# A change to a kernel

A Trainium2 kernel in Tile for eight cores. Each change is traced through the code before it is run; then its result is given, and at the end why.

## The inputs

From the reference program:

~~~python
kernel_name = 'mk_hybrid_d1_jaxref_r8_8b4b0c'
~~~

The reference program's inputs, by name, type and shape, before any split over the cores:

~~~text
L0_attn_a_query: bfloat16 [4, 512, 256]
L0_attn_a_key: bfloat16 [2, 256, 256]
L0_attn_a_value: bfloat16 [2, 256, 256]
L0_attn_a_Wqkv: bfloat16 [768, 256]
L0_attn_a_Wproj: bfloat16 [256, 256]
L0_attn_a_bproj: bfloat16 [256]
L0_attn_b_Wq: bfloat16 [256, 2048]
L0_attn_b_Wk: bfloat16 [256, 2048]
L0_attn_b_Wv: bfloat16 [256, 2048]
L0_attn_b_Wb: bfloat16 [256, 16]
L0_attn_b_bb: bfloat16 [16]
L0_attn_b_Wg: bfloat16 [256, 2048]
L0_attn_b_Wo: bfloat16 [2048, 256]
L0_attn_b_qconv_w: bfloat16 [2048, 4]
L0_attn_b_qconv_b: bfloat16 [2048]
L0_attn_b_kconv_w: bfloat16 [2048, 4]
L0_attn_b_kconv_b: bfloat16 [2048]
L0_attn_b_qn_w: bfloat16 [128]
L0_attn_b_qn_b: bfloat16 [128]
L0_attn_b_kn_w: bfloat16 [128]
L0_attn_b_kn_b: bfloat16 [128]
L0_ffn_w1: bfloat16 [256, 256]
L0_ffn_w3: bfloat16 [256, 256]
L0_ffn_w2: bfloat16 [256, 256]
L0_ffn_wr: bfloat16 [8, 256]
~~~

## The kernel

This version passes the check below. Parts that the changes do not touch are left out, as marked.

~~~python
import numpy as np
import ml_dtypes
from concourse import mybir, bass
from concourse.libnrt import PhysicalAddress, get_dma_mask_from_physical, logical_to_physical_core_id
from concourse.kernels.custom_comms.operand import DstId, remote_transfer
BF = mybir.dt.bfloat16
F32 = mybir.dt.float32
ACT = mybir.ActivationFunctionType
ALU = mybir.AluOpType
# ... lines 10 to 15 stand in the diff
        "L0_attn_b_Wk": (None, "hbm"),
        "L0_attn_b_Wv": (None, "hbm"),
        "L0_attn_b_Wg": (None, "hbm"),
        "L0_attn_b_Wo": ("hbm", None),
        "L0_attn_b_Wb": (None, "hbm"),
        "L0_attn_b_bb": ("hbm",),
        "L0_attn_b_qconv_w": ("hbm", None),
        "L0_attn_b_qconv_b": ("hbm",),
# ... lines 24 to 26 left out
def p2p(cc, tc, sem, plan, waits):
    for arm in tc.SwitchCoreId([mybir.EngineType.Pool], n=512):
# ... lines 29 to 34 left out
        else:
            taken = 0
            transfers = []
            for d, src, dst, n_eng in sends:
# ... lines 39 to 41 left out
                assert len(mine) == n_eng
                mask = sum(1 << e for e in mine)
                taken |= mask
                pa = PhysicalAddress.from_phys(pd)
                assert pa.rid == arm.pa.rid
                transfers.append(remote_transfer(
                    dst_ids=[DstId(rid=pa.rid, pnc=pa.pnc)], dma_engine_mask=mask,
                    remote_sem=sem.sem, src=src, dst=dst))
# ... lines 50 to 53 left out
def kernel(tc, ins, outs):
# ... lines 55 to 58 left out
    V, S, G, T = nc.vector, nc.scalar, nc.gpsimd, nc.tensor
# ... lines 60 to 80 left out
    es = contextlib.ExitStack()
    with es:
        cst = es.enter_context(tc.sbuf_pool(name="cst", bufs=1))
        wk = es.enter_context(tc.sbuf_pool(name="wk", bufs=2))
        esa = contextlib.ExitStack()
        pa_ = esa.enter_context(tc.sbuf_pool(name="pa", bufs=1))
# ... lines 87 to 89 left out
        def load_x(b, eng):
            eng.dma_start(out=xall[:, 2 * b:2 * b + 2, :],
                          in_=x[b, bass.ds(half * 256, 256), :].rearrange("(q p) d -> p q d", p=128))
        for a, eng in ((0, nc.scalar), (1, nc.sync)):
            eng.dma_start(out=wraw[:, a, :], in_=wqkv_d[2 * a:2 * a + 2, bass.ds(bq * 48, 48), :])
        for b in range(4):
            load_x(b, nc.scalar if b % 2 == 0 else nc.sync)
        ident = cst.tile([128, 128], BF, name="ident")
        G.memset(ident[:], 1.0)
        G.affine_select(out=ident[:], in_=ident[:], pattern=[[1, 128]], compare_op=ALU.is_equal, fill=0.0, base=0, channel_multiplier=-1)
        def load(name, shape, src, dt=BF, eng=None):
            t = cst.tile(shape, dt, name=name)
# ... lines 102 to 104 left out
        for nm, key in (("wproj", "L0_attn_a_Wproj"), ("w1", "L0_ffn_w1"), ("w3", "L0_ffn_w3"), ("w2", "L0_ffn_w2")):
# ... lines 106 to 116 left out
        xown = load("xown", [128, 2, 256], x.rearrange("b s d -> (b s) d")[bass.ds(pid * 256, 256), :].rearrange("(q p) d -> p q d", p=128))
        bproj = load("bproj", [128, 256], ins["L0_attn_a_bproj"][:].unsqueeze(0).broadcast_to([128, 256]))
        flags = load("flags", [128, 2], c_flag[bass.ds(pid, 1), :].broadcast_to([128, 2]), F32)
# ... lines 120 to 135 left out
        recv = cst.tile([128, 2, 512], BF, name="recv")
        kout = cst.tile([128, 8, 512], BF, name="kout")
        kvo = [pa_.tile([128, 2, 392], BF, name=f"kvo{i}") for i in range(2)]
        kvp = [pa_.tile([128, 2, 392], BF, name=f"kvp{i}") for i in range(2)]
        zeros = cst.tile([128, 272], BF, name="zeros")
        V.memset(zeros[:], 0.0)
        neghalf = cst.tile([128, 16], F32, name="neghalf")
        V.memset(neghalf[:], -0.5)
        epst = cst.tile([128, 1], F32, name="epst")
        V.memset(epst[:], EPS)
        onesb = cst.tile([128, 1], BF, name="onesb")
# ... lines 147 to 151 left out
        cc = es.enter_context(tc.collective(
            replica_groups=GROUPS, sems=8,
            shared_outs=[pall1[:], pall2[:], xrows[:], xT[:], recv[:], kout[:]] + [t[:] for t in kvp]))
        s_p1, s_xr, s_xt, s_rc, s_p2, s_out, s_k0, s_k1 = cc.sems
        def layernorm(src, n, dst, pool, tag):
            P = src(0).shape[0]
            st = pool.tile([P, n, 6], F32, name=tag + "_st")
            mv = pool.tile([P, n, 2], F32, name=tag + "_mv")
            rs = pool.tile([P, n, 1], F32, name=tag + "_rs")
            for i in range(n):
                V.bn_stats(out=st[:, i, :], in_=src(i))
                V.bn_aggr(out=mv[:, i, :], in_=st[:, i, :])
            V.tensor_scalar(out=rs[:], in0=mv[:, :, 1:2], scalar1=EPS, scalar2=None, op0=ALU.add)
            G.tensor_tensor(out=rs[:], in0=rs[:], in1=neghalf[:P, 0:n].unsqueeze(2), op=ALU.pow)
            for i in range(n):
                V.tensor_scalar(out=dst(i), in0=src(i), scalar1=mv[:, i, 0:1], scalar2=rs[:, i, :],
                                op0=ALU.subtract, op1=ALU.mult)
# ... lines 169 to 175 left out
        def kv_tile(b, own, n):
            t = (kvo if own else kvp)[b // 2][:, b % 2, :]
            return t[:, 128 * n:128 * n + 128], t[:, 256 + 68 * n:324 + 68 * n].rearrange("p (j e) -> p j e", e=17)
        for b in range(4):
            for n in range(2):
                G.memset(kv_tile(b, True, n)[1][:, :, 16:17], 1.0)
        ctxn = cst.tile([128, 2, 256], BF, name="ctxn")
        ctxT = cst.tile([128, 2, 256], BF, name="ctxT")
        x1 = cst.tile([128, 2, 256], F32, name="x1")
        QM = {}
        wT = {}
        esq = contextlib.ExitStack()
        psa = esq.enter_context(tc.psum_pool(name="psa", bufs=1))
        def tb(shape, dt=F32):
            return psa.tile(list(shape), dt, name="tb", bufs=2)
        esm = contextlib.ExitStack()
        esm.enter_context(tc.manual_schedule(engines={mybir.EngineType.PE, mybir.EngineType.Activation, mybir.EngineType.DVE, mybir.EngineType.Pool}))
        rden = cst.tile([128, 4, 2, 4, 1], F32, name="rden")
        cpb = [psa.tile([128, 2, 2, 4, 17], F32, name=f"cps{i}") for i in range(2)]
# ... lines 195 to 199 left out
        wsum = wk.tile([96, 2, 1], F32, name="wsum")
        V.reduce_sum(out=wsum[:], in_=wraw[:], axis=AX.X)
        V.tensor_scalar(out=wsum[:], in0=wsum[:], scalar1=1.0 / 256, scalar2=None, op0=ALU.mult)
        wcen = pa_.tile([96, 2, 256], BF, name="wcen")
        for a in range(2):
            V.tensor_scalar(out=wcen[:, a, :], in0=wraw[:, a, :], scalar1=wsum[:, a, :], scalar2=None, op0=ALU.subtract)
        pt = tb((128, 2, 192), BF)
        for a in range(2):
            for k in range(2):
                T.transpose(pt[:, k, 96 * a:96 * a + 96], wcen[:, a, 128 * k:128 * k + 128], ident[:96, :96])
        wqkvT = pa_.tile([128, 2, 192], BF, name="wqkvT")
        for c in range(3):
            V.tensor_copy(out=wqkvT[:, :, 64 * c:64 * c + 64].rearrange("p k (j e) -> p k j e", e=16),
                          in_=pt[:].rearrange("p k (j r) -> p k j r", r=48)[:, :, :, 16 * c:16 * c + 16])
        RS, XP = {}, {}
        def prep_x(b):
            pt = tb((128, 2, 2, 128), BF)
            for i in range(2):
                for k in range(2):
                    T.transpose(pt[:, k, i, :], xall[:, 2 * b + i, 128 * k:128 * k + 128], ident[:])
            XP[b] = pt
        def prep_stats(b):
            st = wk.tile([128, 2, 6], F32, name="lna_st")
            mv = wk.tile([128, 2, 2], F32, name="lna_mv")
            rs = wk.tile([128, 2, 1], F32, name="lna_rs", bufs=4)
            for i in range(2):
                V.bn_stats(out=st[:, i, :], in_=xall[:, 2 * b + i, :])
            for i in range(2):
                V.bn_aggr(out=mv[:, i, :], in_=st[:, i, :])
            V.tensor_scalar(out=rs[:], in0=mv[:, :, 1:2], scalar1=EPS, scalar2=None, op0=ALU.add)
            G.tensor_tensor(out=rs[:], in0=rs[:], in1=neghalf[:, 0:2].unsqueeze(2), op=ALU.pow)
            RS[b] = rs
        def prep_xg(b):
            xg = wk.tile([128, 2, 256], BF, name="xg")
            V.tensor_copy(out=xg[:], in_=XP[b][:].rearrange("p k i t -> p k (i t)"))
            XP[b] = xg
        def prep_qkv(b):
            xg, qk = XP[b], qkt[b % 2]
            pk = tb((128, 2, 192))
# ... lines 239 to 241 left out
            r4 = RS[b][:].unsqueeze(3).broadcast_to([128, 2, 4, 16])
            def src(c):
                return pk[:, :, 64 * c:64 * c + 64].rearrange("p i (j e) -> p i j e", e=16)
            for c in range(2):
                V.tensor_tensor(out=qk[:, 2 * c:2 * c + 2, :].rearrange("p i (j f) -> p i j f", f=32)[:, :, :, 0:16],
                                in0=src(c), in1=r4, op=ALU.mult)
            for i in range(2):
                V.tensor_tensor(out=kv_tile(b, True, i)[1][:, :, 0:16], in0=src(2)[:, i], in1=r4[:, i], op=ALU.mult)
        def prep_t(b):
            pt = tb((128, 4, 128), BF)
            for i in range(4):
                T.transpose(pt[:, i, :], qkt[b % 2][:, i, :], ident[:])
            V.tensor_copy(out=kvo[b // 2][:, b % 2, 0:256], in_=pt[:, 2:4, :].rearrange("p i t -> p (i t)"))
            qs = wk.tile([128, 256], BF, name="qsa")
            V.tensor_copy(out=qs[:], in_=pt[:, 0:2, :].rearrange("p i t -> p (i t)"))
            QM[b] = pa_.tile([128, 4, 256], BF, name=f"QM{b}")
            for j in range(4):
                V.tensor_scalar(out=QM[b][:, j, :], in0=qs[:], scalar1=hmask[:, j:j + 1], scalar2=None, op0=ALU.mult)
        CPS = [cpb[b // 2][:, b % 2] for b in range(4)]
        PE = {}
        units = [(b, own, n) for own in (True, False) for b in range(4) for n in range(2)]
        def u_scores(u):
            b, own, n = units[u]
            ps = psa.tile([128, 4, 256], F32, name="sps", bufs=2)
            for jp in range(2):
                T.matmul(ps[:, 2 * jp:2 * jp + 2, :], kv_tile(b, own, n)[0], QM[b][:, 2 * jp:2 * jp + 2, :], start=True, stop=True)
            pe = wk.tile([128, 4, 256], BF, name="pexp", bufs=3)
            S.activation(out=pe[:], in_=ps[:], func=ACT.Exp, scale=0.25)
            PE[u] = pe
        def u_values(u):
            b, own, n = units[u]
            for j in range(4):
                for q in range(2):
                    T.matmul(CPS[b][:, q, j, :], PE[u][:, j, 128 * q:128 * q + 128], kv_tile(b, own, n)[1][:, j, :],
                             start=False, stop=(not own and n == 1), skip_group_check=True)
        def normalise(b, cps):
# ... lines 278 to 283 stand in the diff
                T.transpose(pt[:, q, :], ctxn[:, q, 128 * k:128 * k + 128], ident[:])
            V.tensor_copy(out=ctxT[:, k, :], in_=pt[:].rearrange("p q t -> p (q t)"))
        def small_weight(nm, alloc, copy):
            pt = alloc((128, 2, 256), BF)
            for k in range(2):
                for o in range(2):
                    T.transpose(pt[:, k, 128 * o:128 * o + 128], wsmall[nm][:, o, 128 * k:128 * k + 128], ident[:])
            wT[nm] = cst.tile([128, 2, 256], BF, name=nm + "T")
            copy(out=wT[nm][:], in_=pt[:])
        def router_weight(alloc, copy):
            pt = alloc((128, 2, 8), BF)
            for k in range(2):
                T.transpose(pt[:, k, :], wr_raw[:, 128 * k:128 * k + 128], ident[:8, :8])
            copy(out=wrT[:], in_=pt[:])
# ... lines 298 to 301 left out
        diag = cst.tile([128, 2, 8, 4, 128], BF, name="diag")
        def constants_b():
            nvf = cst.tile([128, 4], F32, name="nvf")
            G.tensor_copy(out=nvf[:], in_=nv[:])
            vec = cst.tile([128, 4], F32, name="vec")
            G.tensor_tensor(out=vec[:, 0:1], in0=nvf[:, 0:1], in1=nvf[:, 2:3], op=ALU.mult)
            G.tensor_tensor(out=vec[:, 1:2], in0=nvf[:, 2:3], in1=nvf[:, 1:2], op=ALU.mult)
            G.tensor_tensor(out=vec[:, 2:3], in0=nvf[:, 0:1], in1=nvf[:, 3:4], op=ALU.mult)
            pw = cst.tile([128, 128], F32, name="pw")
            G.tensor_scalar(out=pw[:], in0=projm, scalar1=vec[:, 0:1], scalar2=None, op0=ALU.mult)
            gvb = cst.tile([128, 128], F32, name="gvb")
            G.tensor_copy(out=gvb[:], in_=vec[:, 1:2].broadcast_to([128, 128]))
            bqb = cst.tile([128, 128], F32, name="bqb")
            G.tensor_copy(out=bqb[:], in_=nvf[:, 1:2].broadcast_to([128, 128]))
            def m(pcm, i):
                if i == 0:
                    T.matmul(pcm[:, 0:128], projm, pw[:], start=True, stop=True)
                elif i == 1:
                    T.matmul(pcm[:, 128:256], gvb[:], projm, start=True, stop=True)
                else:
                    T.matmul(pcm[:, 256:257], projm, vec[:, 2:3], start=True, stop=True)
                    T.matmul(pcm[:, 257:258], bqb[:], nvf[:, 3:4], start=True, stop=True)
            return nvf, m
        def constants_c(nvf, pcm):
            cms = cst.tile([128, 258], F32, name="cms")
            S.copy(out=cms[:], in_=pcm[:, 0:258])
            cadd = cst.tile([128, 2], F32, name="cadd")
            G.tensor_scalar(out=cadd[:], in0=cms[:, 256:258], scalar1=1.0 / 128, scalar2=None, op0=ALU.mult)
            G.tensor_scalar(out=cmat[:], in0=cms[:, 0:128], scalar1=cadd[:, 0:1], scalar2=None, op0=ALU.add)
            for h in range(4):
# ... lines 332 to 341 stand in the diff
                lambda r: [(r ^ 1, kvo[i][:].rearrange("p b c -> p (b c)"), kvp[i][:].rearrange("p b c -> p (b c)"), 8)],
                lambda r: None)
        for b in range(2):
            prep_x(b)
            prep_stats(b)
            prep_xg(b)
        clear(4)
# ... lines 349 to 355 left out
        for b in range(4):
# ... lines 357 to 369 left out
            if b == 2:
                cc.wait_inc(s_k0, 8, acquire=[kvp[0][:]])
                send_kv(1, s_k1)
                cwf = cst.tile([128, 2, 8, 4], F32, name="cwf")
                G.tensor_copy(out=cwf[:], in_=cw[:])
                G.tensor_copy(out=cbf[:], in_=cb[:])
                cc.wait_inc(s_k1, 8, acquire=[kvp[1][:]])
                nvf, cmm = constants_b()
            if b < 3:
                u_values(2 * b + 1)
        for u in range(7, 16):
            if u + 1 < 16:
                u_scores(u + 1)
# ... lines 383 to 399 stand in the diff
        qx = pb.tile([128, 8, 512], BF, name="qs")
        gx = pb.tile([128, 8, 512], BF, name="gs")
        vx = pb.tile([128, 4, 1024], BF, name="vs")
        ya = [pb.tile([128, 4, 128], BF, name=f"ya{g}") for g in range(2)]
# ... lines 404 to 448 stand in the diff
            dl = wk.tile([128, 2, 1], F32, name="dl")
# ... lines 450 to 484 stand in the diff
            return py
        def xmov(k):
            return xT[:, :, k, :]
        def gate(h):
            pg = bank()
# ... lines 490 to 501 stand in the diff
        def stage_p(c):
            h, i = tiles[c]
# ... lines 504 to 512 stand in the diff
                       (r ^ 1, xflat, xT[:, r % 2, :, :].rearrange("p k t -> p (k t)"), 8)],
# ... lines 514 to 551 stand in the diff
                T.matmul(pgf[:, h, :], bw["Wg"][:, k, 128 * h:128 * h + 128], xfix[:, k, :], start=k == 0, stop=k == 1)
        S.activation(out=gx[:, :, 0:8], in_=pgf[:], func=ACT.Silu)
        pz = bank((128, 4, 8))
        for n in range(4):
            for k in range(2):
                T.matmul(pz[:, n, :], xT[:, n // 2, k, 128 * (n % 2):128 * (n % 2) + 128], wb[:, k, :], start=k == 0, stop=k == 1)
# ... lines 558 to 568 stand in the diff
            sqs[c] = sq
        def stage_s(c):
            h, i = tiles[c]
            for j, t in ((0, dsts[i][:, h, :]), (1, sqs[c][:])):
                for n in range(4):
                    T.matmul(stat[:, n, h, i, j:j + 1], t[:, 128 * n:128 * n + 128], onesb[:], start=True, stop=True)
        mean = pb.tile([128, 4, 8, 2], F32, name="mean")
        var = pb.tile([128, 4, 8, 2], F32, name="var")
        sgm = pb.tile([128, 4, 8, 2], F32, name="sgm")
        lnv = pb.tile([128, 4, 8, 2], F32, name="lnv")
        def variance(g):
            s = slice(4 * g, 4 * g + 4)
            V.tensor_scalar(out=mean[:, :, s], in0=stat[:, :, s, :, 0], scalar1=1.0 / 128, scalar2=None, op0=ALU.mult)
            m2 = wk.tile([128, 4, 4, 2], F32, name="m2")
            V.tensor_tensor(out=m2[:], in0=mean[:, :, s], in1=mean[:, :, s], op=ALU.mult)
            V.scalar_tensor_tensor(out=var[:, :, s], in0=stat[:, :, s, :, 1], scalar=1.0 / 128, in1=m2[:], op0=ALU.mult, op1=ALU.subtract)
            V.tensor_scalar(out=var[:, :, s], in0=var[:, :, s], scalar1=0.0, scalar2=EPS, op0=ALU.max, op1=ALU.add)
        def sigma(g):
            s = slice(4 * g, 4 * g + 4)
            G.tensor_tensor(out=sgm[:, :, s], in0=var[:, :, s], in1=half32[:].rearrange("p (n h i) -> p n h i", n=4, h=4), op=ALU.pow)
        def rows_a(g):
            s = slice(4 * g, 4 * g + 4)
            V.tensor_tensor(out=ya[g][:, :, 0:4], in0=sgm[:, :, s, 1], in1=mean[:, :, s, 1], op=ALU.subtract)
            V.tensor_copy(out=ya[g][:, :, 4:8], in_=sgm[:, :, s, 0])
        def rows_b(g):
            s = slice(4 * g, 4 * g + 4)
            rowt = wk.tile([128, 4, 4], F32, name="rowt")
            V.scalar_tensor_tensor(out=rowt[:], in0=lnv[:, :, s, 0], scalar=-0.5, in1=cum[:, :, s], op0=ALU.mult, op1=ALU.subtract)
            V.tensor_copy(out=yb[g][:, :, 0:4], in_=rowt[:])
            V.scalar_tensor_tensor(out=xcol[:, :, s], in0=lnv[:, :, s, 1], scalar=-0.5, in1=xcol[:, :, s], op0=ALU.mult, op1=ALU.add)
            r1 = wk.tile([128, 4, 4], F32, name="r1")
            V.tensor_tensor(out=r1[:], in0=rowt[:], in1=yb[g][:, :, 0:4], op=ALU.subtract)
            V.tensor_copy(out=yb[g][:, :, 4:8], in_=r1[:])
            V.tensor_tensor(out=yb[g][:, :, 8:12], in0=r1[:], in1=yb[g][:, :, 4:8], op=ALU.subtract)
        def rows_t(y, r):
            pt = bank((128, 512), BF)
            for n in range(4):
                T.transpose(pt[:, 128 * n:128 * n + 128], y[:, n, :], ident[:])
            V.tensor_copy(out=r[:], in_=pt[:])
        def recenter(h):
            pk = bank()
            T.matmul(pk[:], selk[:, h % 4, :], ra[h // 4][:], start=True, stop=True)
            V.tensor_tensor(out=kx[:, h, :], in0=pk[:], in1=kx[:, h, :], op=ALU.add)
        z = pb.tile([128, 4, 8], F32, name="z")
        sp = pb.tile([128, 4, 8], F32, name="sp")
# ... lines 614 to 620 stand in the diff
            T.matmul(pc[:, 4:7, :], onesf[:], sp[:, 0:3, :], start=True, stop=True)
            V.tensor_copy(out=cum[:], in_=pc[:, 0:4, :])
            for m in range(3):
                V.tensor_tensor(out=cum[:, m + 1:4, :], in0=cum[:, m + 1:4, :],
                                in1=pc[:, 4 + m:5 + m, :].broadcast_to([128, 3 - m, 8]), op=ALU.add)
# ... lines 626 to 666 stand in the diff
        def decay(h):
            pr = bank()
            T.matmul(pr[:], selrow[:, h % 4, :], rb[h // 4][:], start=True, stop=True)
            dt = wk.tile([128, 1280], BF, name="dt", bufs=3)
            for i in range(4):
                S.activation(out=dt[:, OFF[i]:OFF[i] + 512 - 128 * i], in_=pr[:, 128 * i:512], func=ACT.Exp, bias=xcol[:, i, h:h + 1])
            for base in (0, 896):
                step = 512 if base == 0 else 128
                dv = dt[:, base:base + 2 * step].rearrange("p (b c) -> p b c", b=2)[:, :, 0:128]
                G.affine_select(out=dv, in_=dv, pattern=[[0, 2], [1, 128]], compare_op=ALU.is_ge, fill=0.0, base=0, channel_multiplier=-1)
            dts[h] = dt
        def query(h):
            pq = bank()
            T.matmul(pq[:], cmat[:], qx[:, h, :], start=True, stop=False)
            T.matmul(pq[:], gm[:, h % 4, :], ra[h // 4][:], start=False, stop=True)
            qt = wk.tile([128, 512], BF, name="qt")
            S.copy(out=qt[:], in_=pq[:])
            qts[h] = qt
        def scores(h):
            pas = [bank(), bank(), bank((128, 256))]
# ... lines 687 to 690 left out
            mt = wk.tile([128, 1280], BF, name="mt")
            for b, (lo, hi) in enumerate(SEG):
                V.tensor_tensor(out=mt[:, lo:hi], in0=pas[b][:], in1=dts[h][:, lo:hi], op=ALU.mult)
            mts[h] = mt
        def values(h):
            po = bank()
            for i in range(4):
                T.matmul(po[:, 128 * i:512], vx[:, i, 128 * h:128 * h + 128], mts[h][:, OFF[i]:OFF[i] + 512 - 128 * i],
                         start=i == 0, stop=i == 3, skip_group_check=True)
# ... lines 700 to 711 stand in the diff
                T.matmul(pso[n // 2][:, n % 2, :], ogs[h][:, 128 * n:128 * n + 128], wo[:, h, :],
                         start=h == 0 and n % 2 == 0, stop=h == 7, skip_group_check=True)
        for h in range(8):
            scores(h)
            if h + 1 < 8:
                query(h + 1)
            if h == 0:
# ... lines 719 to 730 stand in the diff
        S.activation(out=dummy[:], in_=ogs[7][0:1, 0:1], func=ACT.Silu)
        project(7)
        attb = pb.tile([128, 2, 512], BF, name="attb")
        V.tensor_copy(out=attb[:, 0, :], in_=pso[0][:].rearrange("p q o -> p (q o)"))
        S.copy(out=attb[:, 1, :], in_=pso[1][:].rearrange("p q o -> p (q o)"))
        p2p(cc, tc, s_rc,
            lambda r: [(r, attb[:, r % 2, :], recv[:, r % 2, :], 8),
# ... lines 738 to 749 stand in the diff
        kv = kout[:].rearrange("p r (q d) -> p r q d", q=2)
        nc.sync.dma_start(out=ov[8:128, 0, 0, :], in_=kv[8:128, 0, 0, :])
        nc.scalar.dma_start(out=ov[:, 0, 1, :], in_=kv[:, 0, 1, :])
        nc.sync.dma_start(out=ov[:, 1:8, :, :], in_=kv[:, 1:8, :, :])
        part2 = ffn(xnT2)
        cc.remote_dma_broadcast_einops(pall2[:], part2[:].rearrange("p o e -> p (o e)"), remote_sem=s_p2, repeat="R p f -> S p R f")
        cc.wait_inc(s_p2, 16, acquire=[pall2[:]])
        py = ffn_rows(pall2)
        orow = wk.tile([8, 256], BF, name="orow")
        V.tensor_tensor(out=orow[:], in0=py[:], in1=x3[0:8, 0, :], op=ALU.add)
        nc.sync.dma_start(out=out[0, 0:8, :], in_=orow[:])
~~~

## The check

Each version is built for the chip and then run in the instruction-level simulator with its race detector on. The run must end, and the outputs must be finite and agree with the reference within bounds. A version can fail by a data race, a semaphore race, a deadlock, NaN or inf, wrong values, a read of memory that it has not written, or a refusal by the build. The simulator fills memory that was never written with NaN and refuses most reads of bytes that still belong to an earlier tile. Tile gives a tile its slot at its first write; tiles of one tag take their slots in the order in which the code first writes them, while other ready work may be reordered; a deadlock over slots is found when the kernel is built. The race detector takes semaphore waits and drains, with what follows from them, as order. Queue order serves between TensorE's matmuls and transposes, except in the row-tile case below; on another engine it does not order a compute instruction's write after an earlier compute instruction's read, whatever the distance. It also counts as data races, when nothing orders them, two engines on one PSUM bank and 32-partition quadrant, reads included; two matmuls from different row tiles of one tiling mode into one bank and quadrant; and two Pool instructions in which different Q7 cores both read or both write the same 16 partitions, the cores being counted from each operand's start partition. A wait on an engine's compute instruction covers its earlier compute instructions. Most reads of SBUF or PSUM bytes last written under another tensor's name are refused, padding included.

## Change 1, to the kernel above

~~~diff
--- before.py
+++ after.py
@@ -10,6 +10,7 @@
 AX = mybir.AxisListType
 GROUPS = [list(range(8))]
 EPS = 1e-5
+SAFE = 1e25
 def input_shard_spec():
     return {
         "L0_attn_b_Wq": (None, "hbm"),
@@ -278,6 +279,9 @@
             V.reciprocal(out=rden[:, b], in_=cps[:, :, :, 16:17])
             V.tensor_tensor(out=ctxn[:, :, 64 * b:64 * b + 64].rearrange("p q (j e) -> p q j e", e=16), in0=cps[:, :, :, 0:16],
                             in1=rden[:, b].broadcast_to([128, 2, 4, 16]), op=ALU.mult)
+        chk = cst.tile([128, 4, 2, 4, 1], F32, name="chk")
+        def check(b, cps):
+            V.tensor_tensor(out=chk[:, b], in0=cps[:, :, :, 16:17], in1=rden[:, b], op=ALU.max)
         def ctx_t(k, alloc):
             pt = alloc((128, 2, 128), BF)
             for q in range(2):
@@ -332,10 +336,12 @@
                 G.tensor_scalar(out=gm[:, h, :], in0=cms[:, 128:256], scalar1=cadd[:, 1:2], scalar2=msk[:, h:h + 1],
                                 op0=ALU.add, op1=ALU.mult)
         tiles = [(h, i) for h in range(8) for i in (1, 0)]
-        def diagonals(c):
-            h, i = tiles[c]
-            for t in range(4):
+        todo = [(c, t) for c in range(16) for t in range(4)]
+        def diagonals(n):
+            for c, t in todo[:n]:
+                h, i = tiles[c]
                 V.tensor_scalar(out=diag[:, i, h, t, :], in0=ident[:], scalar1=cwf[:, i, h, t:t + 1], scalar2=None, op0=ALU.mult)
+            del todo[:n]
         xpb = cst.tile([128, 2, 256], F32, name="xpb")
         def send_kv(i, sem):
             p2p(cc, tc, sem,
@@ -383,17 +389,96 @@
             u_values(u)
             if u >= 9 and u % 2 == 1:
                 normalise((u - 8) // 2, CPS[(u - 8) // 2])
+                check((u - 8) // 2, CPS[(u - 8) // 2])
             if u == 8:
                 small_weight("wproj", tb, V.tensor_copy)
             if u == 9:
                 V.tensor_tensor(out=xpb[:], in0=xown[:], in1=bproj[:].unsqueeze(1).broadcast_to([128, 2, 256]), op=ALU.add)
             if u == 13:
                 ctx_t(0, tb)
-            if 9 <= u < 15:
-                diagonals(u - 9)
+            if u in (9, 10, 11):
+                small_weight(("w1", "w3", "w2")[u - 9], tb, V.tensor_copy)
+            if u == 12:
+                router_weight(tb, V.tensor_copy)
+            if 12 <= u < 15:
+                diagonals(4)
+        cmax = cst.tile([128, 1], F32, name="cmax")
+        V.reduce_max(out=cmax[:], in_=chk[:].rearrange("p b q j o -> p (b q j o)"), axis=AX.X)
+        bad = cst.tile([128, 1], BF, name="bad")
+        V.tensor_scalar(out=bad[:], in0=cmax[:], scalar1=SAFE, scalar2=None, op0=ALU.is_gt)
         ctx_t(1, tb)
+        pbad = tb((1, 1))
+        T.matmul(pbad[:], bad[:], onesb[:], start=True, stop=True)
+        nbad = cst.tile([1, 1], mybir.dt.int32, name="nbad")
+        S.copy(out=nbad[:], in_=pbad[:])
         esq.close()
         esm.close()
+        psb = es.enter_context(tc.psum_pool(name="psb", bufs=1))
+        def bank(shape=(128, 512), dt=F32):
+            return psb.tile(list(shape), dt, name="bk", bufs=8)
+        es.enter_context(tc.manual_schedule(engines={mybir.EngineType.PE, mybir.EngineType.Activation, mybir.EngineType.DVE}))
+        x1q = [x1[:, q, :] for q in range(2)]
+        def project_a(q):
+            po = bank((128, 256))
+            for k in range(2):
+                T.matmul(po[:], ctxT[:, k, 128 * q:128 * q + 128], wT["wproj"][:, k, :], start=k == 0, stop=k == 1)
+            V.tensor_tensor(out=x1[:, q, :], in0=po[:], in1=xpb[:, q, :], op=ALU.add)
+        def ln_t(xt, dst, make):
+            xnb = [wk.tile([128, 256], BF, name=f"ffx{q}") for q in range(2)]
+            st = [wk.tile([128, 6], F32, name=f"ln_st{q}") for q in range(2)]
+            mv = [wk.tile([128, 2], F32, name=f"ln_mv{q}") for q in range(2)]
+            rs = [wk.tile([128, 1], F32, name=f"ln_rs{q}") for q in range(2)]
+            def power(q):
+                G.tensor_scalar(out=rs[q][:], in0=mv[q][:, 1:2], scalar1=EPS, scalar2=-0.5, op0=ALU.add, op1=ALU.pow)
+            make(0)
+            V.bn_stats(out=st[0][:], in_=xt[:, 0, :])
+            make(1)
+            V.bn_aggr(out=mv[0][:], in_=st[0][:])
+            power(0)
+            V.bn_stats(out=st[1][:], in_=xt[:, 1, :])
+            V.bn_aggr(out=mv[1][:], in_=st[1][:])
+            power(1)
+            for q in range(2):
+                V.tensor_scalar(out=xnb[q][:], in0=xt[:, q, :], scalar1=mv[q][:, 0:1], scalar2=rs[q][:],
+                                op0=ALU.subtract, op1=ALU.mult)
+            for q in range(2):
+                pt = bank((128, 2, 128), BF)
+                for k in range(2):
+                    T.transpose(pt[:, k, :], xnb[q][:, 128 * k:128 * k + 128], ident[:])
+                V.tensor_copy(out=dst[:, :, 128 * q:128 * q + 128], in_=pt[:])
+        xnT1 = cst.tile([128, 2, 256], BF, name="xnT1")
+        ln_t(x1, xnT1, project_a)
+        unsafe = nc.values_load(nbad[0:1, 0:1], min_val=0, max_val=128)
+        with tc.If(unsafe > 0):
+            cflat = ctxn[:].rearrange("p q c -> p (q c)")
+            with tc.For_i(0, 8, 1) as i:
+                for b in range(4):
+                    ps = bank()
+                    for own in (True, False):
+                        t = (kvo if own else kvp)[b // 2][:, b % 2, 0:256]
+                        T.matmul(ps[:, 0 if own else 256:256 if own else 512],
+                                 QM[b][:].rearrange("p j t -> p (j t)")[:, bass.ds(i * 128, 128)], t, start=True, stop=True)
+                    neg = wk.tile([128, 1], F32, name="gneg")
+                    V.reduce_max(out=neg[:], in_=ps[:], axis=AX.X)
+                    V.tensor_scalar(out=neg[:], in0=neg[:], scalar1=-0.25, scalar2=None, op0=ALU.mult)
+                    pr = wk.tile([128, 4, 128], BF, name="gprob")
+                    S.activation(out=pr[:].rearrange("p n k -> p (n k)"), in_=ps[:], func=ACT.Exp, scale=0.25, bias=neg[:])
+                    pt = bank((128, 4, 128), BF)
+                    for n in range(4):
+                        T.transpose(pt[:, n, :], pr[:, n, :], ident[:])
+                    prT = wk.tile([128, 4, 128], BF, name="gprobT")
+                    V.tensor_copy(out=prT[:], in_=pt[:])
+                    pc = bank((128, 17))
+                    for n in range(4):
+                        kv = (kvo if n < 2 else kvp)[b // 2][:, b % 2, :]
+                        T.matmul(pc[:], prT[:, n, :], kv[:, bass.ds((i // 2) * 17 + (256 + 68 * (n % 2)), 17)], start=n == 0, stop=n == 3)
+                    rd = wk.tile([128, 1], F32, name="grd")
+                    V.reciprocal(out=rd[:], in_=pc[:, 16:17])
+                    V.tensor_scalar(out=cflat[:, bass.ds((i % 2) * 256 + (i // 2) * 16 + 64 * b, 16)], in0=pc[:, 0:16],
+                                    scalar1=rd[:], scalar2=None, op0=ALU.mult)
+            for k in range(2):
+                ctx_t(k, bank)
+            ln_t(x1, xnT1, project_a)
         esa.close()
         pb = es.enter_context(tc.sbuf_pool(name="pb", bufs=1, reuse_waits="tile"))
         kx = pb.tile([128, 8, 512], BF, name="ks")
@@ -404,45 +489,28 @@
         yb = [pb.tile([128, 4, 128], BF, name=f"yb{g}") for g in range(2)]
         ra = [pb.tile([128, 512], BF, name=f"ra{g}") for g in range(2)]
         rb = [pb.tile([128, 512], BF, name=f"rb{g}") for g in range(2)]
-        pre = [pb.tile([128, 516], BF, name=f"pre{i}") for i in range(4)]
+        AHEAD = 6
+        pre = [pb.tile([128, 516], BF, name=f"pre{i}") for i in range(AHEAD + 2)]
         for t in ya + yb:
             G.memset(t[:], 0.0)
         for t in pre:
             G.memset(t[:, 0:4], 0.0)
-        psb = es.enter_context(tc.psum_pool(name="psb", bufs=1))
-        def bank(shape=(128, 512), dt=F32):
-            return psb.tile(list(shape), dt, name="bk", bufs=8)
-        es.enter_context(tc.manual_schedule(engines={mybir.EngineType.PE, mybir.EngineType.Activation, mybir.EngineType.DVE}))
         dummy = cst.tile([1, 1], F32, name="dummy")
-        S.activation(out=dummy[:], in_=rden[0:1, 3, 1, 3, :], func=ACT.Silu)
-        for q in range(2):
-            po = bank((128, 256))
-            for k in range(2):
-                T.matmul(po[:], ctxT[:, k, 128 * q:128 * q + 128], wT["wproj"][:, k, :], start=k == 0, stop=k == 1)
-            V.tensor_tensor(out=x1[:, q, :], in0=po[:], in1=xpb[:, q, :], op=ALU.add)
-        small_weight("w1", bank, S.copy)
-        small_weight("w3", bank, S.copy)
-        router_weight(bank, S.copy)
-        small_weight("w2", bank, S.copy)
-        def ln_t(xt, dst, tag):
-            xnb = wk.tile([128, 2, 256], BF, name="ffx")
-            layernorm(lambda i: xt[:, i, :], 2, lambda i: xnb[:, i, :], wk, tag)
-            pt = bank((128, 2, 256), BF)
+        S.activation(out=dummy[:], in_=epst[0:1, :], func=ACT.Silu)
+        def ffn(xnT, fill=(lambda: None,) * 3):
+            ph = [bank((128, 2, 128)) for q in range(2)]
+            pl = bank((128, 2, 8))
+            h1 = [wk.tile([128, 2, 128], BF, name=f"h1{q}") for q in range(2)]
+            h2 = [wk.tile([128, 256], BF, name=f"h2{q}") for q in range(2)]
             for q in range(2):
-                for k in range(2):
-                    T.transpose(pt[:, k, 128 * q:128 * q + 128], xnb[:, q, 128 * k:128 * k + 128], ident[:])
-            V.tensor_copy(out=dst[:], in_=pt[:])
-        def ffn(xnT, mid=lambda: None):
-            ph = bank((128, 2, 256))
-            for o in range(2):
-                for k in range(2):
-                    T.matmul(ph[:, o, :], wT["w1"][:, k, 128 * o:128 * o + 128], xnT[:, k, :], start=k == 0, stop=k == 1)
-            pl = bank((128, 2, 8))
-            for q in range(2):
+                for o in range(2):
+                    for k in range(2):
+                        T.matmul(ph[q][:, o, :], wT["w1"][:, k, 128 * o:128 * o + 128], xnT[:, k, 128 * q:128 * q + 128],
+                                 start=k == 0, stop=k == 1)
                 for k in range(2):
                     T.matmul(pl[:, q, :], xnT[:, k, 128 * q:128 * q + 128], wrT[:, k, :], start=k == 0, stop=k == 1)
-            h1 = wk.tile([128, 2, 256], BF, name="h1")
-            S.activation(out=h1[:], in_=ph[:], func=ACT.Silu)
+                S.activation(out=h1[q][:], in_=ph[q][:], func=ACT.Silu)
+            fill[0]()
             m8 = wk.tile([128, 2, 8], F32, name="m8")
             for q in range(2):
                 V.max(out=m8[:, q, :], in_=pl[:, q, :])
@@ -450,35 +518,33 @@
             V.tensor_tensor(out=dl[:], in0=m8[:, :, 0:1], in1=m8[:, :, 1:2], op=ALU.subtract)
             th = wk.tile([128, 2, 1], F32, name="th")
             S.activation(out=th[:], in_=dl[:], func=ACT.Tanh, scale=0.5)
-            g12 = wk.tile([128, 2, 2], F32, name="g12")
-            V.tensor_scalar(out=g12[:, :, 0:1], in0=th[:], scalar1=0.5, scalar2=0.5, op0=ALU.mult, op1=ALU.add)
-            V.tensor_scalar(out=g12[:, :, 1:2], in0=th[:], scalar1=-0.5, scalar2=0.5, op0=ALU.mult, op1=ALU.add)
-            gk = wk.tile([128, 2, 2, 8], BF, name="gk")
+            eq = wk.tile([128, 2, 2, 8], F32, name="eq")
+            for k in range(2):
+                V.tensor_tensor(out=eq[:, k], in0=pl[:], in1=m8[:, :, k:k + 1].broadcast_to([128, 2, 8]), op=ALU.is_equal)
+            es_ = wk.tile([128, 2, 8], F32, name="eqs")
+            V.tensor_tensor(out=es_[:], in0=eq[:, 0], in1=eq[:, 1], op=ALU.add)
+            ed = wk.tile([128, 2, 8], F32, name="eqd")
+            V.tensor_tensor(out=ed[:], in0=eq[:, 0], in1=eq[:, 1], op=ALU.subtract)
+            V.tensor_tensor(out=ed[:], in0=ed[:], in1=th[:].broadcast_to([128, 2, 8]), op=ALU.mult)
+            gt = wk.tile([128, 2, 8], BF, name="gt")
+            V.tensor_tensor(out=gt[:], in0=ed[:], in1=es_[:], op=ALU.add)
             for q in range(2):
+                ph2 = bank((128, 256))
                 for k in range(2):
-                    V.tensor_scalar(out=gk[:, k, q, :], in0=pl[:, q, :], scalar1=m8[:, q, k:k + 1], scalar2=g12[:, q, k:k + 1],
-                                    op0=ALU.is_equal, op1=ALU.mult)
-            gt = wk.tile([128, 2, 8], BF, name="gt")
-            V.tensor_tensor(out=gt[:], in0=gk[:, 0], in1=gk[:, 1], op=ALU.add)
-            h2 = wk.tile([128, 2, 256], BF, name="h2")
-            ph2 = bank((128, 2, 256))
-            for q in range(2):
-                for k in range(2):
-                    T.matmul(ph2[:, q, :], h1[:, k, 128 * q:128 * q + 128], wT["w3"][:, k, :], start=k == 0, stop=k == 1)
-            S.activation(out=h2[:], in_=ph2[:], func=ACT.Silu)
-            mid()
+                    T.matmul(ph2[:], h1[q][:, k, :], wT["w3"][:, k, :], start=k == 0, stop=k == 1)
+                S.activation(out=h2[q][:], in_=ph2[:], func=ACT.Silu)
+            fill[1]()
             part = wk.tile([128, 2, 8], F32, name="fpart")
             pp = bank((128, 2, 8))
             for o in range(2):
                 for q in range(2):
-                    T.matmul(pp[:, o, :], h2[:, q, 128 * o:128 * o + 128], gt[:, q, :], start=q == 0, stop=q == 1)
-            V.tensor_copy(out=part[:], in_=pp[:])
+                    T.matmul(pp[:, o, :], h2[q][:, 128 * o:128 * o + 128], gt[:, q, :], start=q == 0, stop=q == 1)
+            fill[2]()
+            V.tensor_scalar(out=part[:], in0=pp[:], scalar1=0.5, scalar2=None, op0=ALU.mult)
             return part
         def ffn_rows(pall):
-            tot = wk.tile([128, 16], F32, name="tot")
-            V.reduce_sum(out=tot[:], in_=pall[:].rearrange("p r c -> p c r"), axis=AX.X)
             totb = wk.tile([128, 2, 8], BF, name="totb")
-            V.tensor_copy(out=totb[:], in_=tot[:].rearrange("p (o e) -> p o e", o=2))
+            V.reduce_sum(out=totb[:].rearrange("p o e -> p (o e)"), in_=pall[:].rearrange("p r c -> p c r"), axis=AX.X)
             py = bank((8, 256))
             for k in range(2):
                 T.matmul(py[:], totb[:, k, :], wT["w2"][:, k, :], start=k == 0, stop=k == 1)
@@ -490,12 +556,12 @@
             for k in range(2):
                 T.matmul(pg[:], bw["Wg"][:, k, 128 * h:128 * h + 128], xmov(k), start=k == 0, stop=k == 1)
             S.activation(out=gx[:, h, :], in_=pg[:], func=ACT.Silu)
-        def vproj(n, c):
+        def vproj(n, c, copy):
             pv = bank()
             for k in range(2):
                 T.matmul(pv[:], xT[:, n // 2, k, 128 * (n % 2):128 * (n % 2) + 128],
                          bw["Wv"][:, k, 512 * c:512 * c + 512], start=k == 0, stop=k == 1)
-            V.tensor_copy(out=vx[:, n, 512 * c:512 * c + 512], in_=pv[:])
+            copy(out=vx[:, n, 512 * c:512 * c + 512], in_=pv[:])
         dsts = {1: kx, 0: qx}
         wnm = {1: "Wk", 0: "Wq"}
         sqs = {}
@@ -504,9 +570,7 @@
             pp = bank()
             for k in range(2):
                 T.matmul(pp[:], bw[wnm[i]][:, k, 128 * h:128 * h + 128], xmov(k), start=k == 0, stop=k == 1)
-            V.tensor_copy(out=pre[c % 4][:, 4:516], in_=pp[:])
-        xnT1 = cst.tile([128, 2, 256], BF, name="xnT1")
-        ln_t(x1, xnT1, "lnf")
+            (V.tensor_copy if c % 2 else S.copy)(out=pre[c % (AHEAD + 2)][:, 4:516], in_=pp[:])
         xflat = xnT1[:].rearrange("p k t -> p (k t)")
         p2p(cc, tc, s_xt,
             lambda r: [(r, xflat, xT[:, r % 2, :, :].rearrange("p k t -> p (k t)"), 8),
@@ -514,38 +578,62 @@
             lambda r: None)
         cc.remote_dma_broadcast_einops(xrows[:], x1[0:8, 0, :], remote_sem=s_xr, repeat="R p f -> S p R f")
         cc.wait_inc(s_xt, 16, acquire=[xT[:]])
-        part1 = ffn(xnT1, lambda: [gate(h) for h in range(2)])
+        def fill_a():
+            diagonals(2)
+        def fill_b():
+            for h in range(2):
+                gate(h)
+            diagonals(4)
+        def fill_c():
+            for h in range(2, 5):
+                gate(h)
+        part1 = ffn(xnT1, (fill_a, fill_b, fill_c))
         cc.remote_dma_broadcast_einops(pall1[:], part1[:].rearrange("p o e -> p (o e)"), remote_sem=s_p1, repeat="R p f -> S p R f")
         cc.wait_inc(s_xr, 16, acquire=[xrows[:]])
         cc.wait_inc(s_p1, 16, acquire=[pall1[:]])
-        for h in range(2, 5):
-            gate(h)
+        diagonals(6)
+        stage_p(0)
         py = ffn_rows(pall1)
         x2r = wk.tile([8, 1, 256], F32, name="x2r")
         V.tensor_tensor(out=x2r[:, 0, :], in0=py[:], in1=xrows[:, 0, :], op=ALU.add)
-        xr = wk.tile([8, 1, 256], BF, name="xr")
-        layernorm(lambda i: x2r[:, i, :], 1, lambda i: xr[:, i, :], wk, "lnr")
+        yfl = wk.tile([8, 256], F32, name="yfl")
+        xr = wk.tile([8, 256], BF, name="xr")
+        str_ = wk.tile([8, 6], F32, name="lnr_st")
+        mvr = wk.tile([8, 2], F32, name="lnr_mv")
+        rsr = wk.tile([8, 1], F32, name="lnr_rs")
+        V.bn_stats(out=str_[:], in_=x2r[:, 0, :])
+        V.bn_aggr(out=mvr[:], in_=str_[:])
+        G.tensor_scalar(out=rsr[:], in0=mvr[:, 1:2], scalar1=EPS, scalar2=-0.5, op0=ALU.add, op1=ALU.pow)
+        diagonals(3)
+        V.tensor_scalar(out=xr[:], in0=x2r[:, 0, :], scalar1=mvr[:, 0:1], scalar2=rsr[:], op0=ALU.subtract, op1=ALU.mult)
         for h in range(5, 8):
             gate(h)
-        for c in range(2):
+        for c in range(1, 3):
             stage_p(c)
         pt = bank((128, 2, 8), BF)
         for k in range(2):
-            T.transpose(pt[:, k, :], xr[:, 0, 128 * k:128 * k + 128], ident[:8, :8])
+            T.transpose(pt[:, k, :], xr[:, 128 * k:128 * k + 128], ident[:8, :8])
         dlt = wk.tile([128, 2, 8], F32, name="dlt")
         V.tensor_tensor(out=dlt[:], in0=pt[:], in1=xT[:, 0, :, 0:8], op=ALU.subtract)
         xfix = wk.tile([128, 2, 8], BF, name="xfix")
         for k in range(2):
             V.scalar_tensor_tensor(out=xfix[:, k, :], in0=dlt[:, k, :], scalar=flags[:, 1:2], in1=xT[:, 0, k, 0:8],
                                    op0=ALU.mult, op1=ALU.add)
+        for c in range(3, AHEAD):
+            stage_p(c)
         V.tensor_copy(out=xT[:, 0, :, 0:8], in_=xfix[:])
-        pfx = bank((128, 2, 8))
-        for c in range(2):
+        pfx = bank((128, AHEAD, 8))
+        for c in range(AHEAD):
             h, i = tiles[c]
             for k in range(2):
                 T.matmul(pfx[:, c, :], bw[wnm[i]][:, k, 128 * h:128 * h + 128], xfix[:, k, :], start=k == 0, stop=k == 1)
-        for c in range(2):
+        for c in range(AHEAD):
             V.tensor_copy(out=pre[c][:, 4:12], in_=pfx[:, c, :])
+        V.tensor_scalar(out=yfl[:], in0=py[:], scalar1=flags[0:8, 0:1], scalar2=None, op0=ALU.mult)
+        V.tensor_tensor(out=x1[0:8, 0, :], in0=x1[0:8, 0, :], in1=yfl[:], op=ALU.add)
+        for n in (1, 2):
+            for c in range(2):
+                vproj(n, c, S.copy if c else V.tensor_copy)
         pgf = bank((128, 8, 8))
         for h in range(8):
             for k in range(2):
@@ -558,11 +646,11 @@
         stat = psb.tile([128, 4, 8, 2, 2], F32, name="bk", bufs=8)
         def stage_c(c):
             h, i = tiles[c]
-            if c + 6 < 16:
-                diagonals(c + 6)
+            diagonals(3)
+            assert not todo or todo[0][0] > c
             pc = bank()
             for t in range(4):
-                T.matmul(pc[:], diag[:, i, h, t, :], pre[c % 4][:, 1 + t:513 + t], start=t == 0, stop=t == 3)
+                T.matmul(pc[:], diag[:, i, h, t, :], pre[c % (AHEAD + 2)][:, 1 + t:513 + t], start=t == 0, stop=t == 3)
             S.activation(out=dsts[i][:, h, :], in_=pc[:], func=ACT.Silu, bias=cbf[:, i, h:h + 1])
             sq = wk.tile([128, 512], BF, name="sq", bufs=4)
             V.tensor_tensor(out=sq[:], in0=dsts[i][:, h, :], in1=dsts[i][:, h, :], op=ALU.mult)
@@ -614,7 +702,6 @@
         cum = pb.tile([128, 4, 8], F32, name="cum")
         xcol = pb.tile([128, 4, 8], F32, name="xcol")
         V.tensor_tensor(out=z[:], in0=pz[:], in1=bbr[:].unsqueeze(1).broadcast_to([128, 4, 8]), op=ALU.add)
-        S.activation(out=sp[:], in_=z[:], func=ACT.Softplus)
         def cumulate():
             pc = bank((128, 7, 8))
             T.matmul(pc[:, 0:4, :], tri, sp[:], start=True, stop=True)
@@ -626,41 +713,41 @@
             V.tensor_tensor(out=xcol[:], in0=cum[:], in1=z[:], op=ALU.add)
             V.tensor_tensor(out=xcol[:], in0=xcol[:], in1=sp[:], op=ALU.subtract)
         for c in range(18):
-            if c + 2 < 16:
-                stage_p(c + 2)
             if c < 16:
                 stage_c(c)
+            if c + AHEAD < 16:
+                stage_p(c + AHEAD)
             if c >= 2:
                 stage_s(c - 2)
-            if c == 3:
+            if c == 2:
+                S.activation(out=sp[:], in_=z[:], func=ACT.Softplus)
+            if c == 4:
                 cumulate()
                 pcm = bank((128, 260))
-            if 4 <= c < 7:
-                cmm(pcm, c - 4)
-            if c == 7:
+            if 5 <= c < 8:
+                cmm(pcm, c - 5)
+            if c == 8:
                 constants_c(nvf, pcm)
-            if c == 4:
-                yfl = wk.tile([8, 256], F32, name="yfl")
-                V.tensor_scalar(out=yfl[:], in0=py[:], scalar1=flags[0:8, 0:1], scalar2=None, op0=ALU.mult)
-                V.tensor_tensor(out=x1[0:8, 0, :], in0=x1[0:8, 0, :], in1=yfl[:], op=ALU.add)
             if c == 9:
                 variance(0)
                 sigma(0)
-            if c == 13:
+            if c in (10, 11):
+                vproj(3, c - 10, S.copy)
+            if c in (12, 13):
+                vproj(0, c - 12, S.copy)
+            if c == 14:
                 rows_a(0)
-            if c == 14:
                 rows_t(ya[0], ra[0])
             if c == 15:
-                S.activation(out=lnv[:, :, 0:4], in_=var[:, :, 0:4], func=ACT.Ln)
-                rows_b(0)
-            if c >= 14:
-                vproj(c - 14, 0)
+                S.preload_act_table_set("natural_log_exp_and_others")
+                recenter(0)
+            if c == 16:
+                recenter(1)
         variance(1)
-        S.activation(out=lnv[:, :, 4:8], in_=var[:, :, 4:8], func=ACT.Ln)
-        rows_t(yb[0], rb[0])
-        recenter(0)
-        vproj(0, 1)
-        vproj(1, 1)
+        S.activation(out=lnv[:], in_=var[:], func=ACT.Ln)
+        S.activation(out=sgm[:, :, 4:8], in_=lnv[:, :, 4:8], func=ACT.Exp, scale=0.5)
+        recenter(2)
+        recenter(3)
         OFF = (0, 512, 1024, 896)
         SEG = ((0, 512), (512, 1024), (1024, 1280))
         dts, qts, mts, ogs = {}, {}, {}, {}
@@ -700,12 +787,11 @@
             og = wk.tile([128, 512], BF, name="og")
             V.tensor_tensor(out=og[:], in0=po[:], in1=gx[:, h, :], op=ALU.mult)
             ogs[h] = og
+        rows_b(0)
+        rows_t(yb[0], rb[0])
         query(0)
         decay(0)
-        vproj(2, 1)
-        vproj(3, 1)
         decay(1)
-        recenter(1)
         pso = [psb.tile([128, 2, 256], F32, name="bk", bufs=8) for i in range(2)]
         def project(h):
             for n in range(4):
@@ -719,12 +805,12 @@
                 rows_b(1)
                 rows_t(yb[1], rb[1])
             if h == 1:
-                S.activation(out=sgm[:, :, 4:8], in_=lnv[:, :, 4:8], func=ACT.Exp, scale=0.5)
                 rows_a(1)
                 rows_t(ya[1], ra[1])
             if h + 2 < 8:
                 decay(h + 2)
-                recenter(h + 2)
+                if h + 2 >= 4:
+                    recenter(h + 2)
             if h >= 1:
                 project(h - 1)
             values(h)
@@ -738,12 +824,14 @@
                        (r ^ 1, attb[:, 1 - r % 2, :], recv[:, r % 2, :], 8)],
             lambda r: (16, [recv[:]]))
         x3 = cst.tile([128, 2, 256], F32, name="x3")
-        V.tensor_tensor(out=x3[:].rearrange("p q o -> p (q o)"), in0=recv[:, 0, :], in1=recv[:, 1, :], op=ALU.add)
-        V.tensor_tensor(out=x3[:], in0=x3[:], in1=x1[:], op=ALU.add)
         x3b = cst.tile([128, 512], BF, name="x3b")
-        S.copy(out=x3b[:], in_=x3[:].rearrange("p q o -> p (q o)"))
+        def make_x3(q):
+            s = slice(256 * q, 256 * q + 256)
+            V.tensor_tensor(out=x3[:, q, :], in0=recv[:, 0, s], in1=recv[:, 1, s], op=ALU.add)
+            V.tensor_tensor(out=x3[:, q, :], in0=x3[:, q, :], in1=x1[:, q, :], op=ALU.add)
+            S.copy(out=x3b[:, s], in_=x3[:, q, :])
         xnT2 = cst.tile([128, 2, 256], BF, name="xnT2")
-        ln_t(x3, xnT2, "lnf")
+        ln_t(x3, xnT2, make_x3)
         cc.remote_dma_broadcast_einops(kout[:], x3b[:], remote_sem=s_out, repeat="R p f -> S p R f")
         cc.wait_inc(s_out, 16, acquire=[kout[:]])
         ov = out.rearrange("b (h q p) d -> p (b h) q d", q=2, p=128)
~~~

### Trace

1. Hunks in order.
- `SAFE`, `chk`, `check`: SBUF [128,4,2,4,1] F32, one read of `cps` per batch.
- `todo`/`diagonals(n)`: a queue of 64 diagonal writes.
- u-loop: three `small_weight` and `router_weight` calls move onto tag `tb`; then `cmax`, `bad`, `pbad`, `nbad`.
- `psb`, `bank` and the manual schedule open earlier; `project_a`, new `ln_t`, and `tc.If` with a `For_i` of 8; `esa.close()` follows.
- `pre` grows from 4 to 8 tiles; `ffn` is split by q, with doubled gates halved at the end; `ffn_rows` reduces straight into BF.
- `vproj` takes a copy engine; `stage_p` alternates copies; the fix covers 6 convolution tiles.
- The c-loop, `recenter`, `rows_*`, Ln and Exp move; `make_x3` runs per q.

2. Guard values. Does `chk` get every byte before `reduce_max`? `check((u - 8) // 2, ...)` runs at u = 9, 11, 13, 15, so b = 0..3, each [128,2,4,1]. The operands are `cps` (PSUM) and `rden` (SBUF), so only one tensor input is in PSUM. `bad` is 0 or 1; the matmul of [128,1] by [128,1] gives at most 128, matching `max_val=128`. ScalarE reads PSUM and writes the int32 `nbad`. The PSUM count in `psa` is tb 2 + sps 2×2 + cps 2 = 8 banks; `pbad` reuses tb.

3. PE writes b=1 into the same bank `cpb[0]` at u=10 while `check(0)` may still read. Both are accesses to one tile from two engines, which Tile serialises by bank.

4. Weights. `small_weight` reads `wsmall[nm]` and `ident`, both written before. Each tb tile is 2·256·2 = 1024 B, under a bank. Its DVE copy releases it before the second next tb is written. `wT` and `wrT` are all filled by u=12, ahead of `ffn`. `xpb` is written at u=9, ahead of `project_a`.

5. Fallback indices. QM viewed as (j t): i·128 = j·256 + q·128 with j = i//2, q = i%2. At i=7 the slice is 896..1024, the end. The value slice starts at 17·3+256+68 = 375 and ends at 392, the width of `kvo`. The output column 256q + 16j + 64b at i=7, b=3 is 256+48+192 = 496, to 512. `ps` is 512 F32, one bank; its two groups are single matmuls in disjoint columns, so the second `start` loses nothing. `kvp` was acquired by `wait_inc(s_k0...)` and `wait_inc(s_k1...)`. `esa.close()` stands after the If, so `pa` bytes are still live there. If the branch is skipped, `xnT1` and `x1` were already written by the `ln_t` before it.

6. `ln_t`. `G.tensor_scalar(... op0=ALU.add, op1=ALU.pow)` works on SBUF only, with `pow` already used on this engine by `G.tensor_tensor`. Statistics are per q; `make(0)` precedes the first `bn_stats`, `make(1)` the second. `dst` is filled for q = 0 and 1.

7. Diagonals. u = 12, 13, 14 pop 12; `fill_a` 2 → 14; `fill_b` 4 → 18; then 6 → 24 and 3 → 27. `stage_c(c)` pops 3 first: 30 after c=0 (needs 4), 51 after c=7 (needs 32), and all 64 by c=12; slicing an empty list is harmless after that. The assertion holds. `cwf` was written at b=2.

8. Is `pre` overwritten before its read? `stage_p(c + 6)` follows `stage_c(c)` and writes slot (c+6)%8, last read by `stage_c(c-2)`. c=0 writes 6, c=2 writes 0 (read at c=0), c=9 writes 15%8 = 7. Columns 0:4 are set for all 8 tiles. Tiles 0..5 use the old `xT`, so `pfx` covers `range(AHEAD)` and replaces columns 4:12; tile 6 on is projected after `xT[:, 0, :, 0:8]` is fixed. All eight gates run earlier and get `gx[:, :, 0:8]` from `pgf`. Every `vproj` comes after the fix: n = 1, 2 early, n=3 at c = 10, 11, n=0 at c = 12, 13; eight blocks in all.

9. `ffn` arithmetic. The old gates were 0.5±0.5·th. Now `gt` = es + (eq0−eq1)·th, twice that, and `part` multiplies by 0.5. `h1[q]` is [feature, o, token], matching `h1[q][:, k, :]` as lhsT. `eq` reads `pl` from PSUM against SBUF `m8`. Every accumulation pair finishes before the next `start` in its bank.

10. Does `V.reduce_sum(out=totb...)` into BF meet a low-precision check? The old code summed into F32 `tot` and cast afterwards, so the output dtype of a reduction really changes. The Trainium skill says VectorE computes in FP32 internally, so the value matches the old cast. Whether a permission for low precision is open in the omitted lines 55–58 or 60–80 cannot be read. This stays open as a build risk.

11. Bank deadlock. `py` is now held until `yfl`, through gates 5–7, `stage_p` 1..5, `pt` and `pfx`. Each of those others is released by its own ScalarE or DVE read, none of which follows `yfl`. `stat` plus `pcm` (c = 5..8) hold two of eight banks in the loop, leaving six that turn over. In `ffn` the gates wait at most for Silu reads queued before them. No cycle appears.

12. Moves in the tail. `variance(0)` at c=9 follows `stage_s(7)`, the last of heads 0..3. `sigma(0)` precedes `rows_a(0)` at c=14, then `ra[0]`. `recenter(0)` and `recenter(1)` at c = 15, 16 come long after `stage_s` read `kx` 0 and 1; 2 and 3 follow the loop. Ln covers all heads, after `variance(1)`; Exp fills `sgm` 4:8 before `rows_a(1)` at h=1. `recenter(4)` at h=2 uses `ra[1]`; `query(4)` is at h=3. `rows_b(0)` and `rb[0]` precede `decay(0)`; `rb[1]` from h=0 precedes `decay(4)` at h=2. `sp` is written at c=2 and read by `cumulate` at c=4; `constants_c` at c=8 precedes `query(0)`.

13. The earlier update of `x1[0:8, 0, :]` still follows `cc.wait_inc(s_xr, 16, ...)` and the tracked broadcast that reads `x1`. `make_x3` writes both halves of `x3` and `x3b` before the broadcast of `x3b`.

14. Weighing: no race, stale read or slot cycle comes out of the printed lines, and the arithmetic is preserved. The riskiest new access is the conditional region reading `kvo`, `kvp` and `QM`, closed by `esa.close()` after it. The BF reduction is the one unresolved point, a refusal by the build if it fails. The forecast is a pass.

Verdict before the run: it passes the check (chance of passing: 69 in 100).

### Result

The version was refused by the build.

~~~text
AssertionError: tensor_scalar on nc.gpsimd: op0=add and op1=pow must each be one of bypass, add, subtract, mult, max, min, is_equal, is_gt, is_ge, is_le, is_lt, the Pool engine's TENSOR_SCALAR op set (neuron-cc: NCC_IXCG966 "Instruction engine check failed (Pool)"; a bit-vector op pair is a Vector-engine-only form there, NCC_IBIR766). not_equal and the bit-vector ops run on nc.vector.tensor_scalar; divide, pow, mod and abs_max on neither engine's tensor_scalar
~~~

## Trying a fix

The message refuses a `tensor_scalar` on `nc.gpsimd` with `op0=add` and `op1=pow`, because `pow` is outside the Pool engine's set for that instruction. Change 1 writes this pair twice. One is in `power(q)` of the new `ln_t`, where `rs[q]` is made from `mv[q][:, 1:2]`; the other makes `rsr` from `mvr[:, 1:2]`. Step 6 inferred support from `G.tensor_tensor(... op=ALU.pow)`, which is another instruction. The kernel before the change added EPS with `V.tensor_scalar` and raised the result to the power with `G.tensor_tensor` against `neghalf`. A repair has to supply (variance + EPS)^-0.5 without a scalar `pow`. Moving the line to VectorE would not serve, since the message excludes `pow` on both engines. Both places therefore return to the two-instruction form, with per-q statistics kept.

~~~diff
--- before.py
+++ after.py
@@ -430,5 +430,6 @@
             rs = [wk.tile([128, 1], F32, name=f"ln_rs{q}") for q in range(2)]
             def power(q):
-                G.tensor_scalar(out=rs[q][:], in0=mv[q][:, 1:2], scalar1=EPS, scalar2=-0.5, op0=ALU.add, op1=ALU.pow)
+                V.tensor_scalar(out=rs[q][:], in0=mv[q][:, 1:2], scalar1=EPS, scalar2=None, op0=ALU.add)
+                G.tensor_tensor(out=rs[q][:], in0=rs[q][:], in1=neghalf[:, 0:1], op=ALU.pow)
             make(0)
             V.bn_stats(out=st[0][:], in_=xt[:, 0, :])
@@ -604,5 +605,6 @@
         V.bn_stats(out=str_[:], in_=x2r[:, 0, :])
         V.bn_aggr(out=mvr[:], in_=str_[:])
-        G.tensor_scalar(out=rsr[:], in0=mvr[:, 1:2], scalar1=EPS, scalar2=-0.5, op0=ALU.add, op1=ALU.pow)
+        V.tensor_scalar(out=rsr[:], in0=mvr[:, 1:2], scalar1=EPS, scalar2=None, op0=ALU.add)
+        G.tensor_tensor(out=rsr[:], in0=rsr[:], in1=neghalf[:8, 0:1], op=ALU.pow)
         diagonals(3)
         V.tensor_scalar(out=xr[:], in0=x2r[:, 0, :], scalar1=mvr[:, 0:1], scalar2=rsr[:], op0=ALU.subtract, op1=ALU.mult)
~~~

Both refused instructions are gone, and the replacements use forms that the passing kernel already built. The shapes agree: [128, 1] against `neghalf[:, 0:1]`, and [8, 1] against `neghalf[:8, 0:1]`. No tile or space is added, and Tile orders the VectorE write before the Pool read. The refusal stopped the build early, so a second fault may be hidden: the reduction into BF `totb`, the conditional region with its loop, or the table preload. A pass is somewhat more likely than not. Chance of passing: 66 in 100.

The patched version was refused by the build.

~~~text
ValueError: Not accumulating in float32! This might be a precision bug. Fix or silence `with nc.allow_low_precision(reason=...):`
~~~

### A second try, on top of the first

The first fault is gone: the Pool refusal no longer appears, and another fault that it hid now shows. The new message refuses a reduction that does not accumulate in float32. It names no line, but the printed reduction with a narrow output is the one that step 10 left open: `V.reduce_sum(out=totb[:]..., in_=pall[:]...)` in `ffn_rows`, where `totb` is BF. Change 1 removed the F32 tile `tot` that took this sum over the eight ranks. The other new reductions, `cmax` and `neg`, write F32. A repair has to supply a float32 output for the sum and round afterwards for the matmul. Silencing the message would only step round the check, so `tot` and its `tensor_copy` into `totb` return. Both calls of `ffn_rows` are mended by it.

~~~diff
--- before.py
+++ after.py
@@ -546,5 +546,7 @@
         def ffn_rows(pall):
             totb = wk.tile([128, 2, 8], BF, name="totb")
-            V.reduce_sum(out=totb[:].rearrange("p o e -> p (o e)"), in_=pall[:].rearrange("p r c -> p c r"), axis=AX.X)
+            tot = wk.tile([128, 16], F32, name="tot")
+            V.reduce_sum(out=tot[:], in_=pall[:].rearrange("p r c -> p c r"), axis=AX.X)
+            V.tensor_copy(out=totb[:], in_=tot[:].rearrange("p (o e) -> p o e", o=2))
             py = bank((8, 256))
             for k in range(2):
~~~

The sum again lands in F32, and the copy rounds it once to BF, as the passing kernel did. The tile `tot` costs 64 B per partition in each of two buffers, which was affordable before, though `pre` has since grown by four tiles of 1032 B. What remains open is what the build had not reached or finished, `S.preload_act_table_set` and final slot allocation, and after the build the race check in the simulator. A pass is more likely than not. Chance of passing: 71 in 100.

The patched version passed the check.

The run confirms that both refusals are gone; it was not on a chip. The patch cures the faults for the check. It gives up the fused add and power in `power(q)` and for `rsr`, and the direct BF reduction in `ffn_rows`; the rest of change 1 stands. The second try says "A repair has to supply a float32 output"; that is not the only form the build admits, since the message also offers `nc.allow_low_precision`. No other printed line needs the same mending.

## Why change 1 failed

Two build rules decide the case, and both come from the messages. An op is admitted per instruction and engine, so a Pool `tensor_tensor` that takes `pow` says nothing about `tensor_scalar`. A `reduce_sum` whose output is narrower than float32 is refused unless a permission is open around it. Before the change, `layernorm` and `prep_stats` kept the addition and the power apart, and `ffn_rows` summed into an F32 tile before the cast.

On a chip. The build refuses this version, so no program exists and nothing reaches a chip.

The trace in hindsight. Step 6 went wrong. It closed `op0=ALU.add, op1=ALU.pow` with "`pow` already used on this engine by `G.tensor_tensor`", which assumed that one instruction's operation set holds for another on the same engine. The printed code pointed the other way: both older normalisations spend a separate DVE `tensor_scalar` on the addition, then a Pool `tensor_tensor` against a constant tile of -0.5, and `sigma` does its power against `half32` with `tensor_tensor` too. No printed `tensor_scalar` in the kernel before the change uses `pow`. A two-instruction form kept everywhere should have prompted the question. The second place, `rsr`, was visited by no step.

Step 10 rightly saw that the reduction's output became BF and left a build refusal open. The run after the first try showed that refusal, so no permission in the left-out lines covered it. Step 14 was false in calling it the one unresolved point, since the `pow` of step 6 was unsettled too, and its forecast of a pass was wrong.

To carry over. When a change moves an op into another instruction or onto another engine, as in fusing a Vector add and a Pool power into one `tensor_scalar`, check each op against that instruction's own set on that engine; `pow` in Pool `tensor_tensor` does not license it. A `reduce_sum` newly written into BF needs either an F32 output with a later cast or a low-precision permission that is seen to be open.
